# A change to a kernel

A Trainium2 kernel in raw Bass. Each change is traced through the code before it is run; then its result is given, and at the end why.

## The inputs

From the reference program:

~~~python
kernel_name = 'mk_gnn_resnorm_d4_gnn_r8_4a4dd9'
~~~

The reference program's inputs, by name, type and shape:

~~~text
x: float32 [6250, 128]
src: int32 [106250]
dst: int32 [106250]
edge_attr_64: float32 [106250, 64]
node_vec: float32 [6250]
L0_gnn_Wrel1: float32 [512, 128]
L0_gnn_brel1: float32 [512]
L0_gnn_Wroot1: float32 [512, 128]
L0_gnn_g1: float32 [512]
L0_gnn_b1: float32 [512]
L0_gnn_Wrel2: float32 [512, 512]
L0_gnn_brel2: float32 [512]
L0_gnn_Wroot2: float32 [512, 512]
L0_gnn_g2: float32 [512]
L0_gnn_b2: float32 [512]
L0_gnn_Wcls: float32 [128, 512]
L0_gnn_bcls: float32 [128]
L1_gnn_W1: float32 [128, 128]
L1_gnn_b1: float32 [128]
L1_gnn_W2: float32 [128, 128]
L3_gnn_Wl: float32 [128, 128]
L3_gnn_bl: float32 [128]
L3_gnn_Wr: float32 [128, 128]
L3_gnn_br: float32 [128]
L3_gnn_We: float32 [64, 128]
L3_gnn_att: float32 [4, 32]
L3_gnn_bias_out: float32 [128]
L3_gnn_gn_weight: float32 [128]
L3_gnn_gn_bias: float32 [128]
L3_gnn_gn_mean_scale: float32 [128]
~~~

## The kernel

This version passes the check below. Parts that the changes do not touch are left out, as marked.

~~~python
import concourse.bass as bass
from concourse import mybir
from contextlib import ExitStack
F32 = mybir.dt.float32
BF16 = mybir.dt.bfloat16
I32 = mybir.dt.int32
ALU = mybir.AluOpType
ACT = mybir.ActivationFunctionType
AX = mybir.AxisListType
N = 6250
E = 106250
F = 128
DH = 512
DE = 64
HEADS = 4
C = F // HEADS
FN = F + 1
FH = F + HEADS
P = 128
NT = -(-N // P)
NTP = NT + NT % 2
# ... lines 22 to 25 left out
U = 16
# ... lines 27 to 36 left out
BLK = TURNS3
HJ = HEADS * BLK
LEN = U3 * P
FX = F + 2 * HEADS + DE
# ... lines 41 to 45 left out
EPS = 1e-5
W = 2 * F + 1
def wait(eng, sem, value):
    if isinstance(value, int) and value <= 0:
        return
    eng.wait_ge(sem, value)
def turns(eng, body, n, last=0):
    body(0)
    with eng.Fori(1, n) as it:
        body(it)
class Memory:
    def __init__(self, nc, ctx):
        self.nc, self.ctx, self.sems = nc, ctx, []
# ... lines 59 to 63 left out
    def sb(self, name, shape, dt=F32):
        return self.ctx.enter_context(self.nc.sbuf_tensor(name, shape, dt))
    def bank(self, name):
        return self.ctx.enter_context(self.nc.psum_tensor(name, [P, 512], F32))
    def sem(self, name):
        self.sems.append(self.nc.alloc_semaphore(name))
        return self.sems[-1]
# ... lines 71 to 74 left out
def prepare(nc, g, a):
    with ExitStack() as ctx:
# ... lines 77 to 102 left out
        s_x = m.sem("s_x")
# ... lines 104 to 119 left out
        with nc.Block() as block:
            @block.gpsimd
            def _(p):
# ... lines 123 to 138 left out
                p.affine_select(out=g.ident[:, :], in_=g.ident[:, :], compare_op=ALU.not_equal, fill=1.0,
                                base=0, pattern=[[-1, P]], channel_multiplier=1).then_inc(s_init, 1)
# ... lines 141 to 216 left out
                def link(ins):
                    step(ins)
                    v.wait_ge(s_v, done)
# ... lines 220 to 263 left out
def max_pass(nc, g, tag, table, acc, clear=False):
    with ExitStack() as ctx:
# ... lines 266 to 285 left out
        s_go = m.sem(f"s_go{tag}")
# ... lines 287 to 304 left out
        with nc.Block() as block:
# ... lines 306 to 324 left out
                def body(it):
                    for h in range(2):
                        if not isinstance(it, int):
                            s.wait_ge(s_run, it * NG - NG + 2 * h + 2)
                        rows = g.d0flat[bass.ds(it * (U * P) + h * (U * P // 2), U * P // 2)]
                        s.dma_start(reset[:, h, :], rows.partition_broadcast(P)).then_inc(s_rst[h], 16)
                    if clear:
                        s.dma_start(g.M[bass.ds(it * P, P), 0:NT * P], zero[:, :]).then_inc(s_clear, 16)
# ... lines 333 to 384 left out
                def body(it):
                    for q in range(NG):
                        G = it * NG + q
                        for lag, stage in ((3, select), (1, transposed), (2, back)):
                            if not (isinstance(it, int) and q < lag):
                                stage(G - lag, (q - lag) % NG)
# ... lines 391 to 399 left out
            def _(v):
# ... lines 401 to 421 left out
                def add(G, q, k, T):
                    if k == 0:
                        wait(v, s_sel, G + 1)
                    wait(v, s_acc, G * GS + k)
                    to = acc[:, bass.ds(T[k] * P, P)]
                    v.tensor_tensor(to, to, sel[q % 2][:, k * P:(k + 1) * P], ALU.add).then_inc(s_acc, 1)
# ... lines 428 to 444 left out
                def step(it, q, last=0):
# ... lines 446 to 448 left out
                    at = lambda lag: (G - lag, (q - lag) % NG)
# ... lines 450 to 453 left out
                    if new:
# ... lines 455 to 457 left out
                        T = tiles_of(G, tregs)
# ... lines 459 to 470 left out
                    if new:
# ... lines 472 to 475 left out
                        v.tensor_tensor(nd[:, :], posd[:, :], poss, ALU.subtract).then_inc(s_c, 1)
# ... lines 477 to 488 left out
                    if new:
                        v.wait_ge(s_c, G * NCH + 3)
                        v.reciprocal(wn[:, :], dz[:, :]).then_inc(s_c, 1)
# ... lines 492 to 494 left out
                    if new:
                        v.wait_ge(s_c, G * NCH + 4)
                        v.scalar_tensor_tensor(out=w2[:, q % 2, :], in0=nd[:, :], scalar=0.0, in1=wn[:, :],
                                               op0=ALU.is_equal, op1=ALU.subtract).then_inc(s_c, 1)
                def body(it):
                    for q in range(NG):
                        step(it, q)
# ... lines 502 to 506 left out
        self.sem, self.names = sem, names
    def value(self, it, name, j):
        return it * (2 * len(self.names)) + 2 * self.names.index(name) + j + 1
    def wait(self, eng, it, name, j):
        eng.wait_ge(self.sem, self.value(it, name, j))
class Chain:
    def __init__(self, eng, sem, it, per):
        self.eng, self.sem, self.base, self.per, self.n = eng, sem, it * per, per, 0
    def link(self, ins):
        self.n += 1
        ins.then_inc(self.sem, 1)
        self.eng.wait_ge(self.sem, self.base + self.n)
    def end(self):
        assert self.n == self.per, (self.n, self.per)
def nodes_layernorm(v, ch, x, tmp, mean, var, s_root):
    ch.link(v.tensor_reduce(mean, x, AX.X, ALU.add))
    ch.link(v.tensor_scalar(mean, mean, 1.0 / F, None, ALU.mult))
    ch.link(v.tensor_tensor(x, x, bc_last(mean, F), ALU.subtract))
    ch.link(v.tensor_tensor(tmp, x, x, ALU.mult))
    ch.link(v.tensor_reduce(var, tmp, AX.X, ALU.add))
    ch.link(v.tensor_scalar(var, var, 1.0 / F, EPS, ALU.mult, ALU.add))
    ready = ch.n
    v.wait_ge(s_root, 1)
    ch.link(v.reciprocal(var, var))
    ch.link(v.tensor_tensor(x, x, bc_last(var, F), ALU.mult))
    return ready
def root_of_variance(block, ready, s, var, s_root):
    @block.scalar
    def _(e):
        e.wait_ge(s, ready)
        e.activation(var[:, :], var[:, :], ACT.Sqrt).then_inc(s_root, 1)
HALF_TILES = NTP // 2
HT = -(-ET // NTP)
def layer0(nc, g, a, tag, first, second):
    both = first and second
    with ExitStack() as ctx:
        m = Memory(nc, ctx)
        KD = DH // P
        sb = lambda name, shape: m.sb(name + tag, shape)
# ... lines 546 to 549 left out
        w12 = sb("w12", [P, 2, F])
        vec = {n: sb(n, [P, DH]) for n in ("brel1", "g1", "b1", "brel2", "g2", "b2")}
        vec.update({n: sb(n, [P, F]) for n in ("bcls", "L1b1")})
        xs, xT = sb("xs", [P, 2, F]), sb("xT", [P, 2, P])
        low, finite = sb("low", [P, 2, P]), sb("finite", [P, 2, P])
        agg = sb("agg", [P, 2, P])
        h = [sb(f"h{i}", [P, 2, DH]) for i in range(2)]
        hT = [sb(f"hT{i}", [P, 2, DH]) for i in range(2)]
# ... lines 558 to 564 stand in the diff
        big = [m.bank(f"big{tag}{j}") for j in range(2)]
        small = [m.bank(f"small{tag}{j}") for j in range(2)]
        s_w = m.sem("s_w" + tag)
        s_load = [m.sem(f"s_load{tag}{j}") for j in range(2)]
        s_store = [m.sem(f"s_store{tag}{j}") for j in range(2)]
        s_chain = m.sem("s_chain" + tag)
        if both:
            keyb = g.posb[:, 0:2 * (HT + 2) * P].rearrange("p (i w) -> p i w", i=2)
# ... lines 573 to 580 left out
        s_go = m.sem("s_go" + tag)
        pe_names, act_names, dve_names = [], [], []
        if first:
            pe_names += ["xT", "h1", "h1T"]
            act_names += ["xs", "xT", "root1", "h1T"] + ([] if both else ["hr"])
            dve_names += ["agg", "var1", "h1"]
        if second:
            pe_names += ["h2", "h2T", "cls", "yT", "x12"]
            act_names += ["root2", "h2T", "rooty", "yT", "x2"]
            dve_names += ([] if both else ["agg2"]) + ["var2", "h2", "vary", "y", "x12"]
        pe = Events(m.sem("s_pe" + tag), pe_names)
        act = Events(m.sem("s_act" + tag), act_names)
        dve = Events(m.sem("s_dve" + tag), dve_names)
        LINKS = 2 * ((2 + 6) * first + 2 * (second and not both) + (6 + 6 + 1) * second)
# ... lines 595 to 601 left out
        with nc.Block() as block:
            if both:
                @block.gpsimd
                def _(p):
                    def body(it):
                        for i in range(2):
                            p.wait_ge(s_cv, (it * 2 + i + 1) * 4)
                            p.sem_inc(s_go, 1)
                            for k in range(HT):
                                p.indirect_dma_start(out=g.M.rearrange("d s -> (d s)").unsqueeze(1),
                                                     out_offset=bass.IndirectOffsetOnAxis(ap=place[:, i, k:k + 1], axis=0),
                                                     in_=cnt[:, i, k:k + 1], in_offset=None).then_inc(s_put[i], 16)
                    turns(p, body, HALF_TILES)
            @block.sync
            def _(s):
                for to, of in loads:
                    s.dma_start(to, of).then_inc(s_w, 16)
                def body(it):
                    if both:
                        for i in range(2):
                            if not isinstance(it, int):
# ... lines 623 to 625 left out
                    for j in range(2):
                        T = it * 2 + j
                        if first and not both:
                            act.wait(s, it, "h1T", j)
                            s.dma_start(g.hT[bass.ds(T * P, P), :], hT[0][:, j, :]).then_inc(s_store[j], 16)
                            act.wait(s, it, "hr", j)
                            for q in range(KD):
                                s.dma_start(g.hq[q][bass.ds(T * P, P), 0:F], hr[:, j, q * F:(q + 1) * F]
                                            ).then_inc(s_store[j], 16)
                        if second:
                            if not both:
                                if not isinstance(it, int):
                                    pe.wait(s, it - 1, "h2", j)
                                s.dma_start(hT[0][:, j, :], g.hT[bass.ds(T * P, P), :]).then_inc(s_load[j], 16)
# ... lines 640 to 646 stand in the diff
                turns(s, body, HALF_TILES)
                if both:
# ... lines 649 to 656 stand in the diff
                    for j in range(2):
                        dve.wait(s, it, name, j)
                        s.activation(root[:, i, j:j + 1], mv[:, i, j, 1:2], ACT.Sqrt).then_inc(act.sem, 1)
                def body(it):
                    J = range(2)
                    if first:
                        for j in J:
                            s.activation(xs[:, j, :], g.xflat[:, bass.ds((it * 2 + j) * F, F)], ACT.Copy
                                         ).then_inc(act.sem, 1)
                        for j in J:
                            pe.wait(s, it, "xT", j)
                            s.activation(xT[:, j, :], tr[j][:, 0:P], ACT.Copy).then_inc(act.sem, 1)
                        roots(it, "var1", 0)
                        for j in J:
                            pe.wait(s, it, "h1T", j)
                            if not both and not isinstance(it, int):
                                s.wait_ge(s_store[j], it * (16 * (1 + KD)))
                            s.activation(hT[0][:, j, :], tr[j][:, :], ACT.Relu).then_inc(act.sem, 1)
                        if not both:
# ... lines 676 to 678 left out
                    if second:
                        roots(it, "var2", 1)
                        for j in J:
                            pe.wait(s, it, "h2T", j)
                            s.activation(hT[1][:, j, :], tr[j][:, :], ACT.Relu).then_inc(act.sem, 1)
                        roots(it, "vary", 2)
                        for j in J:
                            pe.wait(s, it, "yT", j)
# ... lines 687 to 695 stand in the diff
                t.wait_ge(s_w, 16 * len(loads))
                def body(it):
                    J = range(2)
                    later = not isinstance(it, int)
                    if first:
                        for j in J:
                            act.wait(t, it, "xs", j)
                            if later and not both:
# ... lines 704 to 716 left out
                    if second:
                        for j in J:
                            if both:
# ... lines 720 to 723 left out
                            for k in range(KD):
                                ins = t.matmul(big[j][:, :], hT[0][:, j, k * P:(k + 1) * P], wroot2[:, k, :],
                                               start=k == 0, stop=both and k == KD - 1)
                            if not both:
# ... lines 728 to 736 left out
                        for j in J:
                            act.wait(t, it, "h2T", j)
                            if later:
                                act.wait(t, it - 1, "x2", j)
# ... lines 741 to 753 left out
            def _(v):
                v.wait_ge(s_w, 16 * len(loads))
                def body(it):
# ... lines 757 to 759 left out
                    def count(n):
                        if not both:
                            return
                        for c in range(counted[0], counted[0] + n):
# ... lines 764 to 773 left out
                            if k == HT - 1:
# ... lines 775 to 777 left out
                                at = bass.ds((it * 2 + i) * HT, HT)
# ... lines 779 to 781 left out
                                v.tensor_tensor(move[:, :], move[:, :], g.other[:, at], ALU.bitwise_and).then_inc(s_cv, 1)
                                v.wait_ge(s_cv, (it * 2 + i) * 4 + 3)
                                v.tensor_tensor(place[:, i, :], g.place[:, at], move[:, :], ALU.bitwise_xor).then_inc(s_cv, 1)
                        counted[0] += n
                    def stats(j, i, x):
                        ch.link(v.bn_stats(st[:, i, j, :], x))
                        v.sem_inc(s_go, 1)
                        ch.link(v.bn_aggr(mv[:, i, j, :], st[:, i, j, :]))
                        v.tensor_scalar(mv[:, i, j, 1:2], mv[:, i, j, 1:2], EPS, None, ALU.add).then_inc(dve.sem, 1)
                    def norm(j, i, x, root_of):
                        act.wait(v, it, root_of, j)
                        ch.link(v.reciprocal(mv[:, i, j, 1:2], root[:, i, j:j + 1]))
                        ch.link(v.tensor_scalar(x, x, mv[:, i, j, 0:1], mv[:, i, j, 1:2], ALU.subtract, ALU.mult))
# ... lines 795 to 806 left out
                    if first:
                        for j in J:
                            part = g.accT[:, bass.ds((it * 2 + j) * P, P)]
# ... lines 810 to 812 left out
                            v.tensor_tensor(agg[:, j, :], finite[:, j, :], part, ALU.mult).then_inc(dve.sem, 1)
                        affine(0, "h1", ("brel1", "g1", "b1"), "root1")
                    if second:
# ... lines 816 to 837 left out
                        for j in J:
                            pe.wait(v, it, "x12", j)
                            to = g.yflat[:, bass.ds((it * 2 + j) * F, F)]
# ... lines 841 to 852 left out
            def _(v):
                v.memset(half[:, :, :], 0.5).then_inc(s_half, 1)
            @block.sync
            def _(s):
                s.wait_ge(s_half, 1)
                for q in range(DH // F):
                    s.dma_start(g.hq[q][:, F:2 * F].rearrange("(t p) f -> p t f", p=P), half[:, :, :]).then_inc(s_out, 16)
                    s.dma_start(g.hq[q][0:N, 2 * F:2 * F + 1], a["node_vec"].unsqueeze(1)).then_inc(s_out, 16)
                s.wait_ge(s_out, 32 * (DH // F))
# ... lines 862 to 866 left out
            def _(s):
                s.dma_start(g.agg2[q, :, :], g.accT).then_inc(s_k, 16)
                s.wait_ge(s_k, 16)
def all_have_equal(nc, g):
    CH = 512
# ... lines 872 to 897 left out
            def _(t):
                for c, (lo, n) in enumerate(chunks):
                    t.wait_ge(s_v, max(1, c))
                    t.matmul(shown[c % 2][:, 0:n], g.ones[:, :], high[:, lo:lo + n], start=True, stop=True
                             ).then_inc(s_t, 1)
def sum_pass(nc, g, tag, table, acc):
    with ExitStack() as ctx:
# ... lines 905 to 909 left out
        s_idx, s_go = m.sem(f"s_idx{tag}"), m.sem(f"s_go{tag}")
# ... lines 911 to 914 left out
        with nc.Block() as block:
# ... lines 916 to 947 left out
            def _(v):
# ... lines 949 to 955 left out
                def add(G, q):
                    v.load(regs, g.T[0:1, bass.ds(G * GS, GS)])
                    T = [v.snap(r, min_val=0, max_val=NT - 1) for r in regs]
                    wait(v, s_sel, G + 1)
                    for k in range(GS):
                        wait(v, s_acc, G * GS + k)
                        to = acc[:, bass.ds(T[k] * FN, FN)]
# ... lines 963 to 978 left out
def finish1(nc, g, tag):
    with ExitStack() as ctx:
        m = Memory(nc, ctx)
        mean, var = m.sb("mean1" + tag, [P, NTP]), m.sb("var1" + tag, [P, NTP])
        acc = g.acc[:, :].rearrange("p (t f) -> p t f", f=FN)
        s, s_root = m.sem("s_fin1" + tag), m.sem("s_root1" + tag)
# ... lines 985 to 987 left out
            def _(v):
                ch = Chain(v, s, 0, 0)
                ch.link(v.tensor_copy(g.deg[:, :], acc[:, :, F]))
                ch.link(v.tensor_tensor(g.y[:, :, :], g.y[:, :, :], bc_last(g.deg[:, :], F), ALU.mult))
                ch.link(v.tensor_tensor(g.xflat, g.xflat, g.yflat, ALU.add))
                ch.link(v.tensor_tensor(g.x[:, :, :], g.x[:, :, :], acc[:, :, 0:F], ALU.add))
                ready.append(nodes_layernorm(v, ch, g.x[:, :, :], g.y[:, :, :], mean[:, :], var[:, :], s_root))
            root_of_variance(block, ready[0], s, var, s_root)
CHAINS = 8
def scatter_pass(nc, g):
    HP = U * P // 2
    with ExitStack() as ctx:
# ... lines 1000 to 1008 left out
        before = m.sb("before2", [P, GS])
# ... lines 1010 to 1027 left out
        s_add = [m.sem(f"s_add2{i}") for i in range(CHAINS)]
        s_go = m.sem("s_go2")
        LK = 4
        with nc.Block() as block:
            @block.gpsimd
            def _(p):
# ... lines 1034 to 1036 left out
                p.affine_select(out=lower[:, :], in_=lower[:, :], compare_op=ALU.is_gt, fill=0.0,
                                base=0, pattern=[[-1, P]], channel_multiplier=1).then_inc(s_ini, 1)
# ... lines 1039 to 1058 left out
            def _(s):
# ... lines 1060 to 1062 left out
                def body(it):
                    for h in range(2):
                        if not isinstance(it, int):
                            s.wait_ge(s_same, it * NG - NG + 2 * h + 2)
                        at = bass.ds(it * (U * P) + h * HP, HP)
                        s.dma_start(dstb[:, h, :], g.drelflat[at].partition_broadcast(P)).then_inc(s_b[h], 16)
                        s.dma_start(srcb[:, h, :], g.srcflat[at].partition_broadcast(P)).then_inc(s_b[h], 16)
# ... lines 1070 to 1076 left out
                def body(it):
                    for q in range(NG):
                        G = it * NG + q
                        wait(s, s_v, G + 1)
                        wait(s, s_s, G - 1)
                        s.activation(val[:, q % 2, :], vps[q % 2][:, :], ACT.Copy).then_inc(s_vc, 1)
                        if not (isinstance(it, int) and q < 1):
                            sums(G - 1, (q - 1) % NG)
# ... lines 1085 to 1087 left out
            def _(t):
# ... lines 1089 to 1097 left out
                def body(it):
                    for q in range(NG):
                        G = it * NG + q
                        t.load(regs, g.T[0:1, bass.ds(G * GS, GS)])
                        T = [t.snap(r, min_val=0, max_val=NT - 1) for r in regs]
# ... lines 1103 to 1113 left out
            def _(v):
# ... lines 1115 to 1117 left out
                def body(it):
                    for q in range(NG):
# ... lines 1120 to 1141 left out
                        v.tensor_scalar(far[:, :], srcs, spare[:, :], -1.0, ALU.subtract, ALU.mult).then_inc(s_c, 1)
# ... lines 1143 to 1150 left out
def add_sums(nc, g):
    with ExitStack() as ctx:
        m = Memory(nc, ctx)
        part = [m.sb(f"part{i}", [P, NTP, F]) for i in range(2)]
        s, s_ld = m.sem("s_fin2g"), [m.sem(f"s_ld2{i}") for i in range(2)]
        with nc.Block() as block:
            @block.sync
            def _(y):
                for c in range(CHAINS):
                    wait(y, s, c - 1)
                    y.dma_start(part[c % 2][:, :, :], g.sums[c][0:NP, :].rearrange("(t p) f -> p t f", p=P)
                                ).then_inc(s_ld[c % 2], 16)
            @block.vector
            def _(v):
                ch = Chain(v, s, 0, 0)
                for c in range(CHAINS):
                    v.wait_ge(s_ld[c % 2], 16 * (c // 2 + 1))
                    ch.link(v.tensor_tensor(g.x[:, :, :], g.x[:, :, :], part[c % 2][:, :, :], ALU.add))
def dense_tables(nc, g, a):
    with ExitStack() as ctx:
# ... lines 1171 to 1182 left out
        first, after = m.sb("first_t", [P, KB]), m.sb("after_t", [P, KB])
# ... lines 1184 to 1188 left out
        s_ini, s_ld = m.sem("s_init_t"), m.sem("s_ldt")
# ... lines 1190 to 1192 left out
        with nc.Block() as block:
            @block.gpsimd
            def _(p):
# ... lines 1196 to 1200 left out
                p.iota(spare[:, :], [[P, KB * P]], base=0, channel_multiplier=1).then_inc(s_ini, 1)
                p.memset(g.earlier[:, :], EARLIER).then_inc(s_ini, 1)
                p.wait_ge(s_ini, 7)
                p.affine_select(out=g.earlier[:, :], in_=g.earlier[:, :], compare_op=ALU.is_gt, fill=1.0,
                                base=P, pattern=[[-1, 3 * P]], channel_multiplier=1).then_inc(s_ini, 1)
            @block.sync
            def _(s):
                s.wait_ge(s_ini, 4)
                for to, name in ((dst_i, "dst"), (src_i, "src")):
                    s.dma_start(to[:, 0:ET // P, :], a[name][0:full * P].rearrange("(b p e) -> p b e", p=P, e=P)).then_inc(s_ld, 16)
                    s.dma_start(to[0:EF - full, ET // P, :],
                                a[name][full * P:EF * P].rearrange("(p e) -> p e", e=P)).then_inc(s_ld, 16)
                    s.dma_start(to[EF - full:EF - full + 1, ET // P, 0:EREM], a[name][EF * P:E].unsqueeze(0)).then_inc(s_ld, 16)
                s.dma_start(next_i[:, 0:ET // P], a["dst"][P:(full + 1) * P].rearrange("(b p e) -> p b e", p=P, e=P)[:, :, 0]
                            ).then_inc(s_ld, 16)
                s.dma_start(next_i[0:EF - full - 1, ET // P:ET // P + 1],
                            a["dst"][(full + 1) * P:EF * P].rearrange("(p e) -> p e", e=P)[:, 0:1]).then_inc(s_ld, 16)
                s.dma_start(next_i[EF - full - 1:EF - full, ET // P:ET // P + 1],
                            a["dst"][EF * P:EF * P + 1].unsqueeze(0)).then_inc(s_ld, 16)
# ... lines 1220 to 1225 left out
            def _(t):
                t.wait_ge(s_v, 16)
                i = 0
                for b in range(KB):
                    for of in (key, src_f, dst_f):
                        wait(t, s_cp, i - 1)
                        t.transpose(tr[i % 2][:, 0:P], of[:, b, :], g.ident[:, :]).then_inc(s_tr, 1)
                        i += 1
                t.matmul(badp[:, 0:1], g.ones[:, :], bad[:, :], start=True, stop=True).then_inc(s_bad, 1)
            @block.vector
            def _(v):
                ch = Chain(v, s_v, 0, 0)
                v.wait_ge(s_ld, 16 * 9)
# ... lines 1239 to 1247 left out
                ch.link(v.tensor_scalar(pad[:, :, :], dst_f[:, :, :], float(N), None, ALU.is_ge))
                ch.link(v.scalar_tensor_tensor(out=key[:, :, :], in0=pad[:, :, :], scalar=float(1 << 23), in1=key[:, :, :],
                                               op0=ALU.mult, op1=ALU.add))
                ch.link(v.tensor_scalar(first[:, :], dst_f[:, :, 0], float(N), None, ALU.min))
                ch.link(v.tensor_tensor(whole[:, :], first[:, :], dst_f[:, :, P - 1], ALU.is_equal))
                ch.link(v.tensor_scalar(after[:, :], next_i[:, :], float(N), None, ALU.min))
                ch.link(v.tensor_tensor(wide[:, :], after[:, :], first[:, :], ALU.subtract))
# ... lines 1255 to 1258 left out
                assert ch.n == 16
                i = 0
                for b in range(KB):
                    for to in (g.keycol[:, b * P:(b + 1) * P], cols_i[:, 0, b * P:(b + 1) * P], cols_i[:, 1, b * P:(b + 1) * P]):
                        v.wait_ge(s_tr, i + 1)
                        v.tensor_copy(to, tr[i % 2][:, 0:P]).then_inc(s_cp, 1)
                        i += 1
                v.wait_ge(s_cp, i)
                ch.link(v.tensor_scalar(mask[:, :], cols_i[:, 1, :], NT * P, -1, ALU.is_ge, ALU.mult))
                ch.link(v.tensor_scalar(cols_i[:, 1, :], cols_i[:, 1, :], 13, None, ALU.arith_shift_left))
                ch.link(v.tensor_tensor(g.place[:, :], cols_i[:, 0, :], cols_i[:, 1, :], ALU.bitwise_or))
                ch.link(v.tensor_scalar(spare_row[:, :], spare_row[:, :], 13, None, ALU.arith_shift_left))
                ch.link(v.tensor_tensor(spare[:, :], spare[:, :], spare_row[:, :], ALU.bitwise_or))
                ch.link(v.tensor_tensor(g.other[:, :], g.place[:, :], spare[:, :], ALU.bitwise_xor))
                ch.link(v.tensor_tensor(mask[:, :], mask[:, :], g.other[:, :], ALU.bitwise_and))
                ch.link(v.tensor_tensor(g.place[:, :], g.place[:, :], mask[:, :], ALU.bitwise_xor))
# ... lines 1275 to 1280 stand in the diff
    PAIRS = CH // 2
    assert NT == WC * CH + 1 and CH == 2 * PAIRS
    with ExitStack() as ctx:
        m = Memory(nc, ctx)
        x3 = m.sb("x3d", [P, NT, 3, F], BF16)
        part = 7
        rest = m.sb("restd", [P, 2, part, F])
        mat = m.sb("matd", [P, 2, NT, WC * P], BF16)
        ps = [m.bank(f"psd{i}") for i in range(4)]
        s_x, s_ld, s_pe, s_add = m.sem("s_xd"), [m.sem(f"s_ldd{i}") for i in range(2)], m.sem("s_ped"), m.sem("s_addd")
        tmp = m.sb("tmpd", [P, 4, F])
        with nc.Block() as block:
            @block.sync
            def _(s):
                def load(c, b, w):
                    s.dma_start(mat[:, b, :, 0:w * P],
                                g.M[0:NT * P, bass.ds(c * (WC * P), w * P)].rearrange("(t p) s -> p t s", p=P)
                                ).then_inc(s_ld[b], 16)
                def body(it):
                    for b in range(2):
                        wait(s, s_pe, (it * 2 + b - 1) * WC)
                        load(it * 2 + b, b, WC)
                load(0, 0, WC)
                load(1, 1, WC)
                with s.Fori(1, PAIRS) as it:
                    for b in range(2):
                        s.wait_ge(s_pe, (it * 2 + b - 1) * WC)
                        load(it * 2 + b, b, WC)
                s.wait_ge(s_pe, (CH - 1) * WC)
                load(CH, 0, 1)
            @block.tensor
            def _(t):
                t.wait_ge(s_x, 4 * NT // part)
                def tile(S, b, k):
                    wait(t, s_add, S - 3)
                    for T in range(NT):
                        ins = t.matmul(ps[k][:, 0:3 * F], mat[:, b, T, k * P:(k + 1) * P],
                                       x3[:, T, :, :].rearrange("p i f -> p (i f)"), start=T == 0, stop=T == NT - 1)
                    ins.then_inc(s_pe, 1)
                def body(it):
                    for b in range(2):
                        t.wait_ge(s_ld[b], 16 * (it + 1))
                        for k in range(WC):
                            tile((it * 2 + b) * WC + k, b, k)
                turns(t, body, PAIRS)
                t.wait_ge(s_ld[0], 16 * (PAIRS + 1))
                tile(CH * WC, 0, 0)
            @block.vector
            def _(v):
                n = 0
                def link(ins):
                    nonlocal n
                    ins.then_inc(s_x, 1)
                    n += 1
                for c in range(NT // part):
                    at = slice(c * part, (c + 1) * part)
                    r = rest[:, c % 2, :, :]
                    link(v.tensor_copy(x3[:, at, 0, :], g.x[:, at, :]))
                    v.wait_ge(s_x, n)
                    link(v.tensor_tensor(r, g.x[:, at, :], x3[:, at, 0, :], ALU.subtract))
                    v.wait_ge(s_x, n)
                    link(v.tensor_copy(x3[:, at, 1, :], r))
                    v.wait_ge(s_x, n)
                    link(v.tensor_tensor(x3[:, at, 2, :], r, x3[:, at, 1, :], ALU.subtract))
                v.wait_ge(s_x, n)
                assert n == 4 * NT // part
                def add(S, k):
                    to = g.xflat[:, bass.ds(S * F, F)]
                    v.wait_ge(s_pe, S + 1)
                    v.tensor_tensor(tmp[:, k, :], to, ps[k][:, 0:F], ALU.add).then_inc(s_x, 1)
                    v.wait_ge(s_x, S * 2 + 4 * NT // part + 1)
                    v.tensor_tensor(tmp[:, k, :], tmp[:, k, :], ps[k][:, F:2 * F], ALU.add).then_inc(s_x, 1)
                    v.wait_ge(s_x, S * 2 + 4 * NT // part + 2)
                    v.tensor_tensor(to, tmp[:, k, :], ps[k][:, 2 * F:3 * F], ALU.add).then_inc(s_add, 1)
                def body(it):
                    for i in range(2 * WC):
                        add(it * (2 * WC) + i, i % WC)
                turns(v, body, PAIRS)
                add(CH * WC, 0)
def finish2(nc, g):
    with ExitStack() as ctx:
        m = Memory(nc, ctx)
        mean, var = m.sb("mean2", [P, NTP]), m.sb("var2", [P, NTP])
        tmp = m.sb("tmp2", [P, NTP, F])
        ready, s_root, s_fin = [], m.sem("s_root2"), m.sem("s_fin2")
        with nc.Block() as block:
            @block.vector
            def _(v):
                ch = Chain(v, s_fin, 0, 0)
                ready.append(nodes_layernorm(v, ch, g.x[:, :, :], tmp[:, :, :], mean[:, :], var[:, :], s_root))
            root_of_variance(block, ready[0], s_fin, var, s_root)
def layer3_nodes(nc, g, a):
    with ExitStack() as ctx:
# ... lines 1374 to 1378 left out
        xr, rest = m.sb("xr3w", [P, 2, F]), m.sb("rest3", [P, 2, F])
# ... lines 1380 to 1382 left out
        s_store = [m.sem(f"s_store3{j}") for j in range(2)]
        pe = Events(m.sem("s_pe3"), ["xT", "lr"])
        act = Events(m.sem("s_act3"), ["xs", "xT"])
        dve = Events(m.sem("s_dve3"), ["xl", "xr", "hi", "rest", "mid", "lo"])
        with nc.Block() as block:
            @block.sync
            def _(s):
# ... lines 1390 to 1392 left out
                def body(it):
                    for j in range(2):
                        dve.wait(s, it, "xl", j)
                        s.dma_start(g.xl_rows[bass.ds((it * 2 + j) * P, P), :], xl[:, j, :]).then_inc(s_store[j], 16)
                    for j in range(2):
                        dve.wait(s, it, "xr", j)
                        s.dma_start(g.xr_rows[bass.ds((it * 2 + j) * P, P), :], xr[:, j, :]).then_inc(s_store[j], 16)
                turns(s, body, HALF_TILES)
                for j in range(2):
                    s.wait_ge(s_store[j], 32 * HALF_TILES)
            @block.scalar
            def _(s):
                def body(it):
                    for j in range(2):
                        if not isinstance(it, int):
                            pe.wait(s, it - 1, "xT", j)
                        s.activation(xs[:, j, :], g.xflat[:, bass.ds((it * 2 + j) * F, F)], ACT.Copy).then_inc(act.sem, 1)
                    for j in range(2):
                        pe.wait(s, it, "xT", j)
                        s.activation(xT[:, j, :], tr[j][:, 0:P], ACT.Copy).then_inc(act.sem, 1)
                turns(s, body, HALF_TILES)
# ... lines 1414 to 1428 left out
            def _(v):
                v.wait_ge(s_w, 64)
                def part(it, j, i):
# ... lines 1432 to 1454 left out
def score_pass(nc, g, a):
    HP = 2 * GS * P
    with ExitStack() as ctx:
# ... lines 1458 to 1481 left out
        s_go = m.sem("s_go3")
# ... lines 1483 to 1485 left out
        with nc.Block() as block:
# ... lines 1487 to 1549 left out
            def _(t):
                regs = [t.alloc_register(f"v3{j}") for j in range(GS)]
                def body(it):
                    for q in range(NG3):
                        G, c, b = it * NG3 + q, q % NG, q % 2
                        t.load(regs, g.T[0:1, bass.ds(G * GS, GS)])
                        T = [t.snap(r, min_val=0, max_val=NT - 1) for r in regs]
# ... lines 1557 to 1568 left out
            def _(v):
# ... lines 1570 to 1574 left out
                def heads(it, q):
                    G = it * NG3 + q
                    wait(v, s_w, G + 1)
                    to = g.score[:, :].rearrange("p (c h j) -> p c h j", h=HEADS, j=BLK)[:, GS * q:GS * (q + 1), :, bass.ds(it, 1)]
# ... lines 1579 to 1606 left out
                def body(it):
                    for q in range(NG3):
                        step(it, q)
                turns(v, body, TURNS3)
                step(TURNS3, 0, False)
def segment_weights(nc, g):
    with ExitStack() as ctx:
# ... lines 1614 to 1616 left out
        S = m.sb("S6", [HJ, LEN])
# ... lines 1618 to 1627 left out
        small = m.bank("small6")
# ... lines 1629 to 1637 left out
        with nc.Block() as block:
            @block.vector
            def _(v):
# ... lines 1641 to 1680 left out
                for b in range(Q):
                    part = slice(b * 4 * P, (b + 1) * 4 * P)
# ... lines 1683 to 1691 left out
            def _(s):
                for h in range(HEADS):
                    s.dma_start(reset[h * BLK:(h + 1) * BLK, 0:LEN],
                                g.d0row[0:SPX, :].rearrange("(j c) e -> j (c e)", c=U3)).then_inc(s_rst, 16)
# ... lines 1696 to 1734 left out
def self_loops(nc, g, a):
    with ExitStack() as ctx:
# ... lines 1737 to 1745 left out
        s_c, s_x, s_e = m.sem("s_cl"), m.sem("s_xln"), m.sem("s_el")
        pe = Events(m.sem("s_pel"), ["lT", "z"])
        act = Events(m.sem("s_actl"), ["ls", "lT", "z"])
        LINKS = 13
        s_go = m.sem("s_gol")
        acc = g.out[:, :].rearrange("p (t f) -> p t f", f=FX)
        with nc.Block() as block:
            @block.sync
            def _(s):
                s.dma_start(xl[:, :, :], g.xl_rows.rearrange("(t p) f -> p t f", p=P)).then_inc(s_x, 16)
                s.dma_start(xr[:, :, :], g.xr_rows.rearrange("(t p) f -> p t f", p=P)).then_inc(s_x, 16)
# ... lines 1757 to 1786 left out
            def _(v):
                ch = Chain(v, s_c, 0, 0)
                deg = g.deg[:, :]
# ... lines 1790 to 1809 left out
def weighted_pass(nc, g, a):
    with ExitStack() as ctx:
# ... lines 1812 to 1827 left out
        with nc.Block() as block:
            @block.sync
            def _(s):
                def body(it):
                    for q in range(NG3):
                        G, c = it * NG3 + q, q % NG
                        wait(s, s_val, G - NG + 1)
                        s.dma_start(rows[:, c, :].rearrange("p (k f) -> p k f", k=GS),
                                    g.rows[bass.ds(G * GS, GS), :, :].rearrange("k e f -> e k f")).then_inc(s_r[c], 16)
                turns(s, body, TURNS3)
# ... lines 1838 to 1879 left out
            def _(v):
# ... lines 1881 to 1883 left out
                def add(G, q):
                    v.load(regs, g.T[0:1, bass.ds(G * GS, GS)])
                    T = [v.snap(r, min_val=0, max_val=NT - 1) for r in regs]
                    wait(v, s_o, G + 1)
                    for k in range(GS):
                        wait(v, s_out, G * GS + k)
                        to = g.out[:, bass.ds(T[k] * FX, FX)]
                        v.tensor_tensor(to, to, ops[q % 2][k // 2][:, (k % 2) * FX:(k % 2 + 1) * FX], ALU.add
                                        ).then_inc(s_out, 1)
                def body(it):
                    for q in range(NG3):
                        G, c = it * NG3 + q, q % NG
                        wait(v, s_o, G - NG + 1)
                        v.tensor_tensor(hot[:, c, :, :], bc_mid(g.iota_n[:, :], GS),
                                        bc_last(g.drel[:, bass.ds(G * GS, GS)], P), ALU.is_equal).then_inc(s_hot, 1)
                        if not (isinstance(it, int) and q < 2):
                            add(G - 2, (q - 2) % NG)
# ... lines 1901 to 1903 left out
def finish3(nc, g, a):
    with ExitStack() as ctx:
# ... lines 1906 to 1916 left out
        s, s_w, s_root, s_sum, s_groot = m.sem("s5"), m.sem("s_w5"), m.sem("s_root5"), m.sem("s_sum5"), m.sem("s_gr5")
        ready = []
        with nc.Block() as block:
            @block.sync
            def _(e):
                e.dma_start(xl[:, :, :], g.xl_rows.rearrange("(t p) f -> p t f", p=P)).then_inc(s_w, 16)
                for n in names:
                    e.dma_start(vec[n][:, :], a["L3_gnn_" + n].partition_broadcast(P)).then_inc(s_w, 16)
            @block.vector
            def _(v):
# ... lines 1927 to 1929 left out
                acc = g.out[:, :].rearrange("p (t f) -> p t f", f=FX)
# ... lines 1931 to 1965 left out
            def _(t):
                for i, (bank, rows) in enumerate(((mp, out[:, :]), (vp, sqf))):
                    t.wait_ge(s, ready[i])
                    for T in range(NT):
                        w = g.valid if T == NT - 1 else g.ones
                        ins = t.matmul(bank[:, 0:F], w[:, :], rows[:, T * F:(T + 1) * F], start=T == 0, stop=T == NT - 1)
                    ins.then_inc(s_sum, 1)
            @block.scalar
            def _(e):
                e.wait_ge(s, ready[2])
                e.activation(scale[:, :], scale[:, :], ACT.Sqrt).then_inc(s_groot, 1)
                e.wait_ge(s, ready[3])
                e.activation(var[:, :], var[:, :], ACT.Sqrt).then_inc(s_root, 1)
# ... lines 1979 to 1986 left out
            def _(s):
                s.dma_start(g.We[:, :], a["L3_gnn_We"][:, :]).then_inc(s_w, 16)
                s.dma_start(g.att[:, :], a["L3_gnn_att"].rearrange("h c -> (h c)").partition_broadcast(P)).then_inc(s_w, 16)
                s.wait_ge(s_w, 32)
# ... lines 1991 to 2007 left out
def build(nc, a, out):
# ... lines 2009 to 2021 left out
    g.x2 = dram("x2", (NP, F))
    g.sums = [dram(f"sums{c}", (NP + P, F)) for c in range(CHAINS)]
    g.M = dram("edge_counts", (TURNS * P, PITCH), BF16)
# ... lines 2025 to 2028 left out
    with ExitStack() as ctx:
        ctx.enter_context(nc.allow_non_contiguous_dma(reason="columns of positions and node tiles, a few thousand words"))
# ... lines 2031 to 2034 left out
        g.T = m.sb("T", [1, SPX], I32)
# ... lines 2036 to 2042 left out
        g.deg = m.sb("deg", [P, NTP])
        g.x = m.sb("x_nodes", [P, NTP, F])
        g.xflat = g.x[:, :, :].rearrange("p t f -> p (t f)")
        with ExitStack() as c12:
            m12 = Memory(nc, c12)
            g.acc = m12.sb("acc", [P, NTP * FN])
            g.accT = g.acc[:, 0:NP]
            g.y = m12.sb("y_nodes", [P, NTP, F])
            g.yflat = g.y[:, :, :].rearrange("p t f -> p (t f)")
            with ExitStack() as c0:
                m0 = Memory(nc, c0)
# ... lines 2054 to 2057 left out
                with ExitStack() as cp:
                    g.posb = Memory(nc, cp).sb("posb", [P, NP])
                    prepare(nc, g, a)
                    dense_tables(nc, g, a)
                    max_pass(nc, g, "a", g.xp[0:N, :], g.accT, True)
                    all_have_equal(nc, g)
                    lack = nc.values_load(g.lack[0:1, 0:1], min_val=0, max_val=N + 2 * KB * P)
                    with nc.If(lack > 0):
# ... lines 2066 to 2068 left out
                        for q in range(DH // F):
                            max_pass(nc, g, f"q{q}", g.hq[q][0:N, :], g.accT)
                            keep_agg2(nc, g, q)
                        layer0(nc, g, a, "s", False, True)
                        sum_pass(nc, g, "1g", g.x2[0:N, :], g.acc[:, :])
                        finish1(nc, g, "g")
                        scatter_pass(nc, g)
                        add_sums(nc, g)
# ... lines 2077 to 2084 stand in the diff
        store(nc, g, out)
def store(nc, g, out):
    with ExitStack() as ctx:
        s_o = Memory(nc, ctx).sem("s_stored")
        with nc.Block() as block:
            @block.sync
            def _(s):
                s.dma_start(out[0:(NT - 1) * P, :].rearrange("(t p) f -> p t f", p=P), g.x[:, 0:NT - 1, :]).then_inc(s_o, 16)
                s.dma_start(out[(NT - 1) * P:N, :], g.x[0:N - (NT - 1) * P, NT - 1, :]).then_inc(s_o, 16)
                s.wait_ge(s_o, 32)
def kernel(**inputs):
# ... lines 2096 to 2102 left out
    for name, v in inputs.items():
        v = np.asarray(v)
        if name in transposed:
            v, name = v.T, transposed[name]
# ... lines 2107 to 2117 left out
    out = nc.dram_tensor("out", (N, F), F32, kind="ExternalOutput").ap()
# ... lines 2119 to 2121 left out
~~~

## The check

Each version is built for the chip and then run in the instruction-level simulator with its race detector on. The run must end, and the outputs must be finite and agree with the reference within bounds. A version can fail by a data race, a semaphore race, a deadlock, NaN or inf, wrong values, a read of memory that it has not written, or a refusal by the build. The simulator fills memory that was never written with NaN and refuses most reads of bytes that still belong to an earlier tile.

## Change 1, to the kernel above

~~~diff
--- before.py
+++ after.py
@@ -558,7 +558,7 @@
         hr = sb("hr", [P, 2, DH])
         agg2, low2 = sb("agg2", [P, 2, DH]), sb("low2", [P, 2, DH])
         y, yT = sb("y", [P, 2, F]), sb("yT", [P, 2, P])
-        x2 = sb("x2", [P, 2, F])
+        x2 = None if both else sb("x2", [P, 2, F])
         st, mv = sb("st", [P, 3, 2, 6]), sb("mv", [P, 3, 2, 2])
         root = sb("root", [P, 3, 2])
         tr = [m.bank(f"tr{tag}{j}") for j in range(2)]
@@ -640,7 +640,7 @@
                                 s.dma_start(agg2[:, j, :].rearrange("p (q n) -> p q n", q=KD),
                                             g.agg2[:, :, bass.ds(T * P, P)].rearrange("q p n -> p q n")
                                             ).then_inc(s_load[j], 16)
-                    if second:
+                    if second and not both:
                         for j in range(2):
                             act.wait(s, it, "x2", j)
                             s.dma_start(g.x2[bass.ds((it * 2 + j) * P, P), :], x2[:, j, :]).then_inc(s_store[j], 16)
@@ -649,8 +649,9 @@
                     for i in range(2):
                         s.wait_ge(s_put[i], 16 * HT * HALF_TILES)
                 per = 16 * HALF_TILES * (1 if second else 1 + KD)
-                for j in range(2):
-                    s.wait_ge(s_store[j], per)
+                if not both:
+                    for j in range(2):
+                        s.wait_ge(s_store[j], per)
             @block.scalar
             def _(s):
                 def roots(it, name, i):
@@ -687,9 +688,13 @@
                             s.activation(yT[:, j, :], tr[j][:, 0:P], ACT.Copy).then_inc(act.sem, 1)
                         for j in J:
                             dve.wait(s, it, "x12", j)
-                            if not isinstance(it, int):
-                                s.wait_ge(s_store[j], it * 16)
-                            s.activation(x2[:, j, :], small[j][:, F:2 * F], ACT.Copy).then_inc(act.sem, 1)
+                            if both:
+                                to = g.accT[:, bass.ds((it * 2 + j) * P, P)]
+                            else:
+                                to = x2[:, j, :]
+                                if not isinstance(it, int):
+                                    s.wait_ge(s_store[j], it * 16)
+                            s.activation(to, small[j][:, F:2 * F], ACT.Copy).then_inc(act.sem, 1)
                 turns(s, body, HALF_TILES)
             @block.tensor
             def _(t):
@@ -1275,6 +1280,123 @@
                 ch.link(v.tensor_tensor(g.other[:, :], g.place[:, :], spare[:, :], ALU.bitwise_xor))
                 v.wait_ge(s_bad, 1)
                 v.tensor_copy(g.bad[:, :], badp[:, 0:1])
+def dense_sum(nc, g):
+    WC = 2
+    CH = NT // WC
+    PAIRS = CH // 2
+    assert NT == WC * CH + 1 and CH == 2 * PAIRS
+    BANKS = 2 * WC
+    with ExitStack() as ctx:
+        m = Memory(nc, ctx)
+        x2 = g.acc[:, 0:NT * F].rearrange("p (t f) -> p t f", f=F)
+        x3 = m.sb("x3s", [P, NT, 3 * F + 2], BF16)
+        part = 7
+        rest = m.sb("rests", [P, 2, part, F])
+        mat = m.sb("mats", [P, 2, NT, WC * P], BF16)
+        tmp, z = m.sb("tmp_ds", [P, BANKS, F]), m.sb("z_ds", [P, BANKS, F])
+        st, mv = m.sb("st_ds", [P, BANKS, 6]), m.sb("mv_ds", [P, BANKS, 2])
+        root = m.sb("root_ds", [P, BANKS])
+        ps = [m.bank(f"pss{i}") for i in range(BANKS)]
+        s_ld = [m.sem(f"s_lds{i}") for i in range(2)]
+        s_x, s_pe, s_add = m.sem("s_x_ds"), m.sem("s_pe_ds"), m.sem("s_add_ds")
+        s_var, s_root, s_chain = m.sem("s_var_ds"), m.sem("s_root_ds"), m.sem("s_chain_ds")
+        s_go = m.sem("s_go_ds")
+        SPLIT = 4 * NT // part + 2
+        with nc.Block() as block:
+            @block.sync
+            def _(s):
+                for c in range(CH + 1):
+                    w = min(WC, NT - c * WC)
+                    wait(s, s_pe, (c - 1) * WC)
+                    s.dma_start(mat[:, c % 2, :, 0:w * P], g.M[c * WC * P:(c * WC + w) * P, 0:NT * P], transpose=True
+                                ).then_inc(s_ld[c % 2], 16)
+            @block.tensor
+            def _(t):
+                t.wait_ge(s_x, SPLIT)
+                def tile(S, b, k):
+                    wait(t, s_add, S - BANKS + 1)
+                    for T in range(NT):
+                        ins = t.matmul(ps[b * WC + k][:, 0:3 * F + 1], mat[:, b, T, k * P:(k + 1) * P],
+                                       x3[:, T, 0:3 * F + 1], start=T == 0, stop=T == NT - 1)
+                    ins.then_inc(s_pe, 1)
+                def body(it):
+                    for b in range(2):
+                        t.wait_ge(s_ld[b], 16 * (it + 1))
+                        for k in range(WC):
+                            tile((it * 2 + b) * WC + k, b, k)
+                turns(t, body, PAIRS)
+                t.wait_ge(s_ld[0], 16 * (PAIRS + 1))
+                tile(CH * WC, 0, 0)
+            @block.scalar
+            def _(e):
+                def one(S, i):
+                    e.wait_ge(s_var, S + 1)
+                    e.activation(root[:, i:i + 1], mv[:, i, 1:2], ACT.Sqrt).then_inc(s_root, 1)
+                def body(it):
+                    for i in range(BANKS):
+                        one(it * BANKS + i, i)
+                turns(e, body, PAIRS)
+                one(PAIRS * BANKS, 0)
+            @block.vector
+            def _(v):
+                n = 0
+                def link(ins):
+                    nonlocal n
+                    ins.then_inc(s_x, 1)
+                    n += 1
+                link(v.memset(x3[:, :, 3 * F:3 * F + 1], 1.0))
+                link(v.memset(g.deg[:, NT:NTP], 0.0))
+                for c in range(NT // part):
+                    at = slice(c * part, (c + 1) * part)
+                    r = rest[:, c % 2, :, :]
+                    hi, mid, lo = (x3[:, at, i * F:(i + 1) * F] for i in range(3))
+                    link(v.tensor_copy(hi, x2[:, at, :]))
+                    v.wait_ge(s_x, n)
+                    link(v.tensor_tensor(r, x2[:, at, :], hi, ALU.subtract))
+                    v.wait_ge(s_x, n)
+                    link(v.tensor_copy(mid, r))
+                    v.wait_ge(s_x, n)
+                    link(v.tensor_tensor(lo, r, mid, ALU.subtract))
+                v.wait_ge(s_x, n)
+                assert n == SPLIT
+                LINKS = 8
+                def add(ch, S, i):
+                    to, of = g.xflat[:, bass.ds(S * F, F)], g.yflat[:, bass.ds(S * F, F)]
+                    v.wait_ge(s_pe, S + 1)
+                    v.tensor_copy(g.deg[:, bass.ds(S, 1)], ps[i][:, 3 * F:3 * F + 1]).then_inc(s_chain, 1)
+                    ch.n += 1
+                    ch.link(v.tensor_tensor(tmp[:, i, :], to, ps[i][:, 0:F], ALU.add))
+                    ch.link(v.tensor_tensor(tmp[:, i, :], tmp[:, i, :], ps[i][:, F:2 * F], ALU.add))
+                    v.tensor_tensor(tmp[:, i, :], tmp[:, i, :], ps[i][:, 2 * F:3 * F], ALU.add).then_inc(s_add, 1)
+                    v.wait_ge(s_add, S + 1)
+                    ch.link(v.scalar_tensor_tensor(out=z[:, i, :], in0=of, scalar=g.deg[:, bass.ds(S, 1)], in1=tmp[:, i, :],
+                                                   op0=ALU.mult, op1=ALU.add))
+                    ch.link(v.bn_stats(st[:, i, :], z[:, i, :]))
+                    v.sem_inc(s_go, 1)
+                    ch.link(v.bn_aggr(mv[:, i, :], st[:, i, :]))
+                    v.tensor_scalar(mv[:, i, 1:2], mv[:, i, 1:2], EPS, None, ALU.add).then_inc(s_var, 1)
+                def norm(ch, S, i):
+                    to = g.xflat[:, bass.ds(S * F, F)]
+                    v.wait_ge(s_root, S + 1)
+                    ch.link(v.reciprocal(mv[:, i, 1:2], root[:, i:i + 1]))
+                    ch.link(v.tensor_scalar(to, z[:, i, :], mv[:, i, 0:1], mv[:, i, 1:2], ALU.subtract, ALU.mult))
+                def body(it):
+                    ch = Chain(v, s_chain, it, BANKS * LINKS)
+                    if isinstance(it, int):
+                        ch.base, ch.n = -2, 2
+                    else:
+                        ch.base = it * (BANKS * LINKS) - 2
+                    for i in range(BANKS):
+                        S = it * BANKS + i
+                        if i or not isinstance(it, int):
+                            norm(ch, S - 1, (i - 1) % BANKS)
+                        add(ch, S, i)
+                turns(v, body, PAIRS)
+                ch = Chain(v, s_chain, 0, 0)
+                ch.base = PAIRS * BANKS * LINKS - 2
+                norm(ch, CH * WC - 1, BANKS - 1)
+                add(ch, CH * WC, 0)
+                norm(ch, CH * WC, 0)
 def dense_pass(nc, g):
     WC = 4
     CH = NT // WC
@@ -2077,8 +2199,9 @@
                     with nc.Else():
                         nc.all_engine_barrier()
                         layer0(nc, g, a, "b", True, True)
-                        sum_pass(nc, g, "1", g.x2[0:N, :], g.acc[:, :])
-                        finish1(nc, g, "")
+                        cp.close()
+                        c0.close()
+                        dense_sum(nc, g)
         dense_pass(nc, g)
         finish2(nc, g)
         layer3(nc, g, a)
~~~

### Trace

**Step 1. Hunks in order.**
- `layer0` buffers: `x2` is `None` when `both`.
- Sync body: the store of `x2` to `g.x2` runs only when `second and not both`.
- Sync tail: the `s_store[j] >= per` waits run only when not `both`.
- Scalar, event "x2": when `both`, it writes `g.accT` columns `(it*2+j)*P` and drops the `s_store` wait.
- New `dense_sum`: SBUF `x3s, rests, mats, tmp_ds, z_ds, st_ds, mv_ds, root_ds`; four PSUM banks; semaphores `s_lds0/1, s_x_ds, s_pe_ds, s_add_ds, s_var_ds, s_root_ds, s_chain_ds, s_go_ds`; it writes `g.xflat` and `g.deg`.
- `build`, Else branch: `sum_pass` and `finish1` give way to `cp.close()`, `c0.close()`, `dense_sum`.

**Step 2. Is `x2 = None` ever indexed?** The printed users are the sync store and the scalar copy, each now on the `not both` side. The fallback `layer0(..., "s", False, True)` has `both` false and still gets its buffer, its stores and its waits.

**Step 3. Do removed `s_store` increments starve a wait?** With `both`, the increments under `first and not both` were already absent, and the remaining ones leave together with the tail wait and the scalar's `it * 16` wait. The h1T wait carries `not both`. Lines 623 to 625 are left out; nothing printed waits on `s_store` there.

**Step 4. Does the scalar overwrite `accT` before it is read?** For it=0, j=0, DVE reads `part = g.accT[:, 0:128]` and increments through `agg`. PE uses `agg` for h1, and the dependencies run on through h2, y and "x12". The scalar waits `dve.wait(s, it, "x12", j)` first. Each tile touches only its own 128 columns; it=24, j=1 ends at 6400, within 6450. Next-trip reads are of other columns. The reuse of `small[j]` remains held by `act.wait(t, it - 1, "x2", j)`. ScalarE may read PSUM and write SBUF, so the operand is legal.

**Step 5. Layout.** Tile S, partition p of `accT` is node S*128+p, features along the free axis. `g.acc[:, 0:NT*F]` viewed as `(t f)` reads exactly that, 6272 columns, all written by 50 tiles.

**Step 6. Is the matrix the right way round?** `g.place` is src | dst<<13, so M is [dst, src]. `dense_pass` uses untransposed M and sums over dst. Layer 1 needs sums over src for each dst, hence stationary [src, dst]. The load takes `g.M[c*256 : c*256+256, 0:6272]` with `transpose=True` into `mat[:, c%2, :, 0:256]`, shape [128, 49, 256]. With src = t*128+p this matches `x3[:, T, ...]`. The Trainium skill's DMA page asks for an HWDGE issuer, an SBUF destination, 2-byte dtype and partitions a multiple of 16: sync, SBUF, bf16, 256 or 128 rows all satisfy it. How the builder folds 6272 columns into a [128, 49] destination is not printed. Alignment to 32 bytes is a second question: `x3` takes 49*386*2 = 37828 bytes, which is 4 past a multiple of 32, so `mat` is aligned only if the allocator rounds. Neither is shown to fail.

**Step 7. Two transposes in flight?** All 25 come from the sync queue, one descriptor stream; the corruption in the Trainium skill's DMA page needs two streams. No other transposing queue appears in this block.

**Step 8. Load handshake.** c=0 and c=1 go at once. c=2 waits `s_pe >= 2`, tiles 0 and 1 done, and reuses slot 0. c=3 waits 4. c=24 waits 46, chunk 22 done. PE waits `16*(it+1)` on `s_ld[b]`, and finally `s_ld[0] >= 208`: chunks 0,2,...,24 are 13 loads, 208. Each slot has one load in flight per semaphore.

**Step 9. Are the M bytes complete?** `max_pass` clears columns 0:6272; scatter writes are awaited by `s_put[i]` at the end of layer0's sync stream, whose waits remain. `dense_pass` later needs the same rectangle.

**Step 10. Split of x2.** Two memsets plus 7*4 links make 30 = `SPLIT`. hi, r, mid each have a wait before the dependent read. Reuse of `rest[c%2]` at c+2 follows waits that cover the `lo` of c. Column 385 of `x3` is unwritten, and the matmul reads only 0:385. Its output, 385 fp32, fits one 2 KiB bank.

**Step 11. Bank reuse.** S mod 4 = b*2+k. S=4 waits `s_add >= 1`, S=48 waits 45 (S=44 finished). The `deg` copy from the same bank completes earlier: the next `ch.link` waits for a count that includes it. DVE reads only after `s_pe >= S+1`, so bank and engine never meet.

**Step 12. Chain counts.** One tile makes 6 increments in `add` (deg, two adds, scalar_tensor_tensor, stats, aggr) and 2 in `norm`: 8. First body: base -2, n 2; after add(0) the target is 6, after norm(0) 8, at the end 4*6+3*2 = 30. it=1: base 32-2 = 30, first norm waits 31. End of it=1: 62, next base 64-2. Tail: base 384-2 = 382. All agree.

**Step 13. Same-engine reads on DVE.** The deg copy is complete before scalar use; the third tmp add is covered by `v.wait_ge(s_add, S + 1)`. `mv` is read after `s_root >= S+1`, which follows the `s_var` increment on the EPS add. Root slot i is rewritten at S+4, after norm(S) was linked. The scalar makes 48+1 roots, matching norms 0 to 48. Could norm(S-1) block add(S)? Its root depends only on `s_var >= S`, already issued. `s_go` is never awaited.

**Step 14. Padding.** Rows 6250..6271 of x2 now enter the matmul with zero counts, so a NaN there would spread. They come from the same hidden rows as `y`, which old `finish1` normalised and `dense_pass` then multiplied by counts; those had to be finite. Tile 49 of x is no longer normalised in layer 1, but was written and is unused by real nodes; `g.deg[:, 49]` is set to 0.

**Step 15. Arithmetic.** z = x + sum + y*deg, as `finish1`; bn variance plus EPS, root, reciprocal gives the same normalisation. Counts and the 1.0 column give deg exactly. Three bf16 parts keep near fp32.

**Step 16. Closing stacks and space.** `cp` closes before `c0`, innermost first, after layer0's last use. Later exits of both are then empty. `dense_sum` uses neither `posb` nor `place`. New buffers total about 101.5 KB plus acc, x, y at 77.0 KB: 178.5 KB at most, against `dense_pass` at about 147 KB plus x, 172.8 KB. The outer remainder is not printed, yet roughly 34 KB below 208 KiB remains for it.

**Step 17. Weighing.** No fault was found in counts, ordering or values. The riskiest new access is the transposing load into a three-dimensional `mat` slot, whose reuse is closed by `wait(s, s_pe, (c - 1) * WC)`; its shape and 32-byte start are the residual build risk. The forecast is a pass.

Verdict before the run: it passes the check (chance of passing: 82 in 100).

### Result

The version passed the check. It also gave the right result on a Trainium2 chip.

## Why change 1 passed

A near version read memory that it had not written, or went out of bounds:

~~~text
RuntimeError: Attempt to read data for sbuf tensor deg (id: 17) accessed memory that's partially uninitialized
~~~

From that version to this one:

~~~diff
--- before.py
+++ after.py
@@ -1302,5 +1302,5 @@
         s_var, s_root, s_chain = m.sem("s_var_ds"), m.sem("s_root_ds"), m.sem("s_chain_ds")
         s_go = m.sem("s_go_ds")
-        SPLIT = 4 * NT // part + 1
+        SPLIT = 4 * NT // part + 2
         with nc.Block() as block:
             @block.sync
@@ -1346,4 +1346,5 @@
                     n += 1
                 link(v.memset(x3[:, :, 3 * F:3 * F + 1], 1.0))
+                link(v.memset(g.deg[:, NT:NTP], 0.0))
                 for c in range(NT // part):
                     at = slice(c * part, (c + 1) * part)
~~~

`g.deg` has `NTP` = 50 columns, since `NT` = 49. Before the change `finish1` filled all of them with `v.tensor_copy(g.deg[:, :], acc[:, :, F])`. The change removes that call in the Else branch. Its replacement writes one column per tile, `g.deg[:, bass.ds(S, 1)]`, for S = 0 to 48: twelve trips of four, plus `add(ch, CH * WC, 0)`. Column 49 has no tile.

A later stage takes the whole buffer: `self_loops` holds `deg = g.deg[:, :]`. Its instructions are left out, so it is the likely reader, not one named by the message.

The line that keeps this right is `link(v.memset(g.deg[:, NT:NTP], 0.0))`. The near version lacks it and fails with "sbuf tensor deg (id: 17) accessed memory that's partially uninitialized". "Partially" fits 49 written columns out of 50.

The count moves with it. The links are 2 memsets plus 4 × 7 = 30, so `SPLIT = 4 * NT // part + 2` matches; the near version had 29 for one memset. PE waits for this count, and `assert n == SPLIT` checks it during the build.

The rule, that in most cases a byte a later stage reads needs a writer, comes from the check and the message.

The trace in hindsight. The forecast was right. Step 14 came nearest the real risk: "`g.deg[:, 49]` is set to 0". It named neither the whole-buffer reader nor `finish1`'s copy as the lost writer, and step 17 ranked the transposing load first instead.

Step 16 is false: "about 101.5 KB" should be 99,412 bytes (37,828 + 7,168 + 50,176 + 4,096 + 144). With 77,000 the sum is 176,412, not "178.5 KB", and 36,580 bytes remain below 208 KiB, not "roughly 34 KB".

Step 14's finite padding rows rested on left-out lines, as did step 16's outer remainder. Step 6's doubts about the fold of `mat` and its 32-byte start are settled by the build, the simulator pass and the right result on the chip.

To carry over. When a whole-buffer write such as `finish1`'s copy into `g.deg` becomes per-tile writes, compare the tile count with the padded width and find who writes the padding columns before any later stage that takes the whole buffer.
